# A change to a kernel

A Trainium2 kernel in raw Bass. Each change is traced through the code before it is run; then its result is given, and at the end why.

## The inputs

The reference program's inputs, by name, type and shape:

~~~text
L0_attn_X: float32 [8, 512, 128]
L0_attn_W_in: float32 [128, 4096]
L0_attn_b_in: float32 [4096]
L0_attn_W_out: float32 [1024, 128]
L0_attn_b_out: float32 [128]
L0_ffn_Wr: float32 [48, 128]
L0_ffn_W1: float32 [48, 4, 128, 128]
L0_ffn_b1: float32 [48, 4, 128]
L0_ffn_W2: float32 [48, 4, 128, 32]
L0_ffn_b2: float32 [48, 4, 32]
L1_attn_ln_g: float32 [128]
L1_attn_ln_b: float32 [128]
L1_attn_Wq: float32 [128, 128]
L1_attn_bq: float32 [128]
L1_attn_Wk: float32 [128, 128]
L1_attn_bk: float32 [128]
L1_attn_Wv: float32 [128, 128]
L1_attn_bv: float32 [128]
L1_attn_Wp: float32 [128, 128]
L1_attn_Wo: float32 [128, 128]
L1_attn_bo: float32 [128]
L1_attn_u_bias: float32 [16, 8]
L1_attn_v_bias: float32 [16, 8]
L1_ffn_gate_w: float32 [128, 8]
L1_ffn_w0: float32 [128, 128]
L1_ffn_b0: float32 [128]
L1_ffn_w1: float32 [128, 128]
L1_ffn_b1: float32 [128]
~~~

## The kernel

This version passes the check below. Parts that the changes do not touch are left out, as marked.

~~~python
from collections import deque
from contextlib import ExitStack
import numpy as np
import concourse.bass as bass
from concourse import mybir
ALU = mybir.AluOpType
ACT = mybir.ActivationFunctionType
F32 = mybir.dt.float32
U32 = mybir.dt.uint32
AX_X = mybir.AxisListType.X
P = 128
LN_EPS = 1e-5
POW_EPS = 1e-4
class Line:
    def __init__(self, name, new_sem, in_order=False):
        self.name, self.new_sem, self.in_order, self.last = name, new_sem, in_order, None
        self.queue, self.waited = [], {}
        self.stage("start")
    def stage(self, stage):
        self.sem, self.count = self.new_sem(f"{self.name}_{stage}"), 0
    def wait(self, *tickets):
        for t in tickets:
            if t is None:
                continue
            sem, value = t
            if self.waited.get(sem.name, 0) < value:
                self.waited[sem.name] = value
                self.queue.append(lambda e, s=sem, v=value: e.wait_ge(s, v))
    def do(self, emit, *needs, signal=True):
        self.wait(*needs, self.last if self.in_order else None)
        if not signal:
            self.queue.append(emit)
            return None
        self.count += 1
        sem = self.sem
        self.queue.append(lambda e: emit(e).then_inc(sem, 1))
        self.last = (sem, self.count)
        return self.last
    def dma(self, lane, out, in_, *needs):
        self.wait(*needs)
        lane.total += 16
        self.queue.append(lambda e: e.dma_start(out, in_).then_inc(lane.sem, 16))
        return (lane.sem, lane.total)
    def play(self, engine):
        for step in self.queue:
            step(engine)
class Lane:
    def __init__(self, sem):
        self.sem, self.total = sem, 0
class Machine:
    def __init__(self, nc, ctx):
        self.nc, self.ctx = nc, ctx
        self.pe = Line("pe", self.semaphore)
        self.act = Line("act", self.semaphore)
        self.dve = Line("dve", self.semaphore)
        self.pool = Line("pool", self.semaphore, in_order=True)
        self.sp = Line("sp", self.semaphore)
        self.stage_ctx = None
    def semaphore(self, name):
        return self.ctx.enter_context(self.nc.semaphore(name))
    def lane(self, name):
        return Lane(self.semaphore(name))
    def sb(self, name, shape, dt=F32):
        return self.ctx.enter_context(self.nc.sbuf_tensor(name, shape, dt))
    def stage_sb(self, name, shape, dt=F32):
        return self.stage_ctx.enter_context(self.nc.sbuf_tensor(name, shape, dt))
    def stage(self, name):
        for line in (self.pe, self.act, self.dve, self.pool, self.sp):
            line.stage(name)
    def close_stage(self):
        lines = (self.pe, self.act, self.dve, self.pool)
        last = [(line.sem, line.count) for line in lines if line.count]
        for line in lines + (self.sp,):
            line.wait(*[t for t in last if t[0] is not line.sem])
            line.wait(*[t for t in last if t[0] is line.sem])
    def matmul(self, out, lhsT, rhs, *needs, start=True, stop=True, signal=True):
        return self.pe.do(lambda e: e.matmul(out, lhsT, rhs, start=start, stop=stop), *needs, signal=signal)
    def transpose(self, out, in_, ident, *needs, signal=True):
        return self.pe.do(lambda e: e.transpose(out, in_, ident), *needs, signal=signal)
    def activate(self, out, in_, func, *needs, **kw):
        return self.act.do(lambda e: e.activation(out, in_, func, **kw), *needs)
    def load_table(self, name):
        self.act.do(lambda e: e.preload_act_table_set(name), signal=False)
    def scalar_op(self, line, out, in_, s1, s2, op0, op1, *needs):
        if op1 is None:
            return line.do(lambda e: e.tensor_scalar(out, in_, s1, None, op0), *needs)
        return line.do(lambda e: e.tensor_scalar(out, in_, s1, s2, op0, op1), *needs)
    def tensor_op(self, line, out, a, b, op, *needs):
        return line.do(lambda e: e.tensor_tensor(out, a, b, op), *needs)
    def copy(self, line, out, in_, *needs):
        return line.do(lambda e: e.tensor_copy(out, in_), *needs)
    def memset(self, line, out, value, *needs):
        return line.do(lambda e: e.memset(out, value), *needs)
def make_constants(m):
    k = m.k = {}
    k["ident"], k["ones"] = m.sb("ident", [P, P]), m.sb("ones", [P, P])
    k["eps"] = m.sb("eps_cols", [P, 4])
    a = m.memset(m.pool, k["ident"][:, :], 0.0)
    m.pool.wait(a)
    m.pool.do(lambda e: e.affine_select(out=k["ident"][:, :], in_=k["ident"][:, :], compare_op=ALU.not_equal,
                                        fill=1.0, base=0, pattern=[[-1, P]], channel_multiplier=1))
    m.memset(m.pool, k["ones"][:, :], 1.0)
    m.memset(m.pool, k["eps"][:, 0:1], POW_EPS)
    m.memset(m.pool, k["eps"][:, 1:2], LN_EPS)
    k["ready"] = m.memset(m.pool, k["eps"][:, 2:3], 0.0)
def row_moments(m, x, tmp, n, *needs):
    stats, mv = tmp[0:2]
    for i in range(n):
        t = m.dve.do(lambda e, i=i: e.bn_stats(stats[:, i, :], x[:, i, :]), *needs, *tmp[4])
    m.dve.wait(t)
    for i in range(n):
        t = m.dve.do(lambda e, i=i: e.bn_aggr(mv[:, i, :], stats[:, i, :]))
    return t
def inverse_deviation(m, tmp, n, t):
    _, mv, lg, rstd = tmp[0:4]
    t = m.activate(lg[:, 0:n], mv[:, 0:n, 1], ACT.Ln, t, m.k["ready"], bias=m.k["eps"][:, 1:2])
    return m.activate(rstd[:, 0:n], lg[:, 0:n], ACT.Exp, t, scale=-0.5, bias=m.k["eps"][:, 2:3])
def normalise_rows(m, x, out, tmp, n, t, *needs):
    mv, rstd = tmp[1], tmp[3]
    for i in range(n):
        r = m.scalar_op(m.dve, out[:, i, :], x[:, i, :], mv[:, i, 0:1], rstd[:, i:i + 1],
                        ALU.subtract, ALU.mult, t, *needs)
    tmp[4][:] = [r]
    return r
def ln_buffers(make, name, n):
    return (make(name + "_stats", [P, n, 6]), make(name + "_mv", [P, n, 2]),
            make(name + "_lg", [P, n]), make(name + "_rstd", [P, n]), [])
def distance_attention(m, d, x1):
    B, T, D = d["X"].shape
    H, E = 16, 64
    G = 4
    NG = H // G
    NT = T // P
    sb = m.stage_sb
    k = m.k
    W = sb("a_W_in", [P, 4, H, E])
# ... lines 137 to 143 left out
    X = sb("a_X", [P, 2, NT, D])
    XT = sb("a_XT", [P, T])
    QA = sb("a_QA", [E + 2, 2, G, T])
    KA = sb("a_KA", [E + 2, 2, G, T])
    GT = sb("a_GT", [P, 3, 2, T])
    V = sb("a_V", [P, 2, NT, G, E])
    SQ = sb("a_SQ", [P, 2, 2, T])
    sums_out = sb("a_sums_out", [P, T])
    S = sb("a_S", [P, 2, G, NT, T])
    W2 = sb("a_W2", [P, 2, T])
    WS = sb("a_WS", [P, G, T])
    RR = sb("a_RR", [P, 2, T])
    HT = sb("a_HT", [P, H // 2, T])
    tmp = ln_buffers(sb, "a_ln", NT)
# ... lines 158 to 180 left out
    src = prj_ps[0:E, 0, 0:4 * H].rearrange("p (q o c) -> p o q c", o=2, c=4)
# ... lines 182 to 197 left out
    def prj_bank():
        i = turn["prj"]
        turn["prj"] = 1 - i
        return i, prj_ps[:, i, :], prj_free[i]
    def load_x(b):
        if b < B and b > 0:
            t_x[b % 2] = m.sp.dma(l_x[b % 2], X[:, b % 2, :, :], d["X"][b].rearrange("(n p) d -> p n d", p=P),
                                  x_used.get(b - 2))
    def transpose_x(b):
        i, bank, free = prj_bank()
        for n in range(NT):
            t = m.transpose(bank[:, n * P:(n + 1) * P], X[:, b % 2, n, :], k["ident"][:, :], t_x[b % 2], free,
                            k["ready"], signal=n == NT - 1)
        xT_ready[b] = m.copy(m.dve, XT[:, :], bank, t, xT_used.get(b - 1))
        prj_free[i] = xT_ready[b]
# ... lines 213 to 216 left out
        for part in parts:
# ... lines 218 to 240 left out
        i, bank, free = prj_bank()
        for part in range(2):
# ... lines 243 to 247 left out
        for part, dst in ((0, QA), (1, KA)):
# ... lines 249 to 289 left out
    def weights(u, h):
        s = u % 2
        flat = S[:, s, h, :, :].rearrange("p n t -> p (n t)")
        t = m.activate(flat, flat, ACT.Ln, d2_done[u, h], k["ready"], bias=k["eps"][:, 0:1])
        w_done[u, h] = m.activate(flat, flat, ACT.Exp, t, scale=-2.0, bias=k["eps"][:, 2:3])
    def sum_tiles(u, h):
        s = u % 2
        m.tensor_op(m.pool, W2[:, :, :], S[:, s, h, 0:2, :], S[:, s, h, 2:4, :], ALU.add, w_done[u, h])
        ws_done[u, h] = m.tensor_op(m.pool, WS[:, h, :], W2[:, 0, :], W2[:, 1, :], ALU.add, ws_used[h])
# ... lines 299 to 302 left out
        rows = [slice(0, E), slice(E, P)]
# ... lines 304 to 317 left out
    def divide_pair(u, pr):
        v, c = to_divide[u, pr]
        a = m.activate(RR[:, pr, :], pv_ps[:, 1, :], ACT.Ln, c, rr_used[pr], bias=k["eps"][:, 0:1])
        pv_free[1] = a
        inverse[u, pr] = m.activate(RR[:, pr, :], RR[:, pr, :], ACT.Exp, a, scale=-1.0, bias=k["eps"][:, 2:3])
    def normalise_pair(u, pr):
        ht = HT[:, 2 * (u % NG) + pr, :]
        rr_used[pr] = ht_ready[0] = m.tensor_op(m.dve, ht, ht, RR[:, pr, :], ALU.mult, inverse[u, pr],
                                                to_divide[u, pr][0])
    to_divide, gate_ready, inverse = {}, {}, {}
    rr_used, ht_ready, ws_used, ws_done = [None, None], [None], [None] * G, {}
    def finish_batch(b):
        Y = X[:, b % 2]
        for n in range(NT):
            t_xb = m.tensor_op(m.pool, Y[:, n, :], Y[:, n, :], bo[:, :], ALU.add, t_b, t_x[b % 2], xT_ready[b])
        i, bank, free = prj_bank()
# ... lines 334 to 341 left out
    def normalise_batch(b):
        o = x1[:, b * NT:(b + 1) * NT, :]
        r = x_used[b] = normalise_rows(m, X[:, b % 2], o, tmp, NT, inverse_deviation(m, tmp, NT, moments[0]))
        load_x(b + 2)
        rows = slice(b * T, (b + 1) * T)
        m.sp.dma(out_lane[0], m.x1_dram[rows, :].rearrange("(n p) d -> p n d", p=P), o, r)
        m.sp.dma(out_lane[1], m.acc_dram[0][rows, :].rearrange("(n p) d -> p n d", p=P), o, r)
# ... lines 349 to 357 left out
        now, before, after = u < units, 0 < u <= units, u + 1 < units
# ... lines 359 to 400 left out
def route(m, d, x1):
    E, D = d["Wr"].shape
    T = x1.shape[1] * P
    C = int(1.5 * T / E)
    HALF = T // 2
    k, sb = m.k, m.stage_sb
    assert C == P
    x1T = sb("r_x1T", [P, T])
    Wr = sb("r_Wr", [E, D])
    WrT = sb("r_WrT", [P, 64])
    L = sb("r_L", [P, HALF])
# ... lines 412 to 418 left out
    pick = sb("r_pick", [P, E])
    rows, mx, ex, sm, rs = (sb("r_rows", [E, C]), sb("r_mx", [E, 1]), sb("r_ex", [E, C]), sb("r_sm", [E, 1]),
                            sb("r_rs", [E, 1]))
    ps = m.ps
    mirror = sb("r_mirror", [P, P])
    m.memset(m.pool, mirror[:, :], 0.0)
    t_mirror = m.pool.do(lambda e: e.affine_select(out=mirror[:, :], in_=mirror[:, :], compare_op=ALU.not_equal,
                                                   fill=1.0, base=1 - P, pattern=[[1, P]], channel_multiplier=1))
    lane = m.lane("r_l")
    t_in = m.sp.dma(lane, Wr[:, :], d["Wr"])
    z = m.memset(m.dve, WrT[:, :], 0.0)
    t = m.transpose(ps[0][:, 0, 0:E], Wr[:, :], k["ident"][0:E, 0:E], t_in)
    w = m.copy(m.dve, WrT[:, 0:E], ps[0][:, 0, 0:E], t, z)
    m.memset(m.dve, off[0:64, :], 0.0)
    t_off = m.memset(m.dve, off[64:P, :], float(HALF))
    x1T_ready, free = [], [w, None]
    for q in range(T // 512):
        bank = ps[0][:, q % 2, :]
        for n in range(4):
            t = m.transpose(bank[:, n * P:(n + 1) * P], x1[:, 4 * q + n, :], k["ident"][:, :], free[q % 2],
                            signal=n == 3)
        free[q % 2] = m.copy(m.dve, x1T[:, q * 512:(q + 1) * 512], bank, t)
        x1T_ready.append(free[q % 2])
    for c in range(HALF // 512):
        out = ps[1 + c // 2][:, c % 2, :]
        m.matmul(out[0:64, :], WrT[:, :], x1T[:, c * 512:(c + 1) * 512], w, x1T_ready[-1])
        t = m.matmul(out[64:P, :], WrT[:, :], x1T[:, HALF + c * 512:HALF + (c + 1) * 512])
        last = m.copy(m.dve, L[:, c * 512:(c + 1) * 512], out, t)
    for r in range(C // 8):
        eight = slice(8 * r, 8 * r + 8)
        t = m.dve.do(lambda e, s=eight: e.max(vals[:, s], L[:, :]), last)
        t = m.dve.do(lambda e, s=eight: e.max_index(idx[:, s], vals[:, s], L[:, :]), t)
        last = m.dve.do(lambda e, s=eight: e.match_replace(L[:, :], vals[:, s], L[:, :], -3.0e38), t)
    t = m.copy(m.dve, idxf[:, :], idx[:, :], last)
    t = m.scalar_op(m.dve, idxf[:, :], idxf[:, :], off[:, 0:1], None, ALU.add, None, t, t_off)
    m.transpose(ps[0][:, 0, 0:P], vals[:, :], k["ident"][:, :], t)
    t = m.transpose(ps[0][:, 0, P:2 * P], idxf[:, :], k["ident"][:, :])
    m.copy(m.dve, vT[:, :], ps[0][:, 0, 0:P], t)
    t = m.copy(m.dve, iT[:, :], ps[0][:, 0, P:2 * P])
    m.matmul(ps[3][:, 0, 0:E], mirror[:, :], vT[:, 64:64 + E], t, t_mirror)
    t = m.matmul(ps[3][:, 0, 64:64 + E], mirror[:, :], iT[:, 64:64 + E])
    m.copy(m.dve, vB[:, :], ps[3][:, 0, 0:E], t)
    t = m.copy(m.dve, iB[:, :], ps[3][:, 0, 64:64 + E])
    m.tensor_op(m.dve, ge[:, :], vT[:, 0:E], vB[:, :], ALU.is_ge, t)
    m.tensor_op(m.dve, best[:, :], vT[:, 0:E], vB[:, :], ALU.max)
    t = m.tensor_op(m.dve, dif[:, :], iT[:, 0:E], iB[:, :], ALU.subtract)
    t = m.tensor_op(m.dve, dif[:, :], dif[:, :], ge[:, :], ALU.mult, t)
    t = m.tensor_op(m.dve, pick[:, :], dif[:, :], iB[:, :], ALU.add, t)
    m.routed = m.copy(m.dve, m.token[:, :], pick[:, :], t)
    t = m.transpose(ps[0][0:E, 1, 0:C], best[:, :], k["ident"][:, :], m.routed)
    a = m.copy(m.dve, rows[:, :], ps[0][0:E, 1, 0:C], t)
    t = m.dve.do(lambda e: e.tensor_reduce(mx[:, :], rows[:, :], AX_X, ALU.max), a)
    t = m.scalar_op(m.dve, rows[:, :], rows[:, :], mx[:, 0:1], None, ALU.subtract, None, t)
    t = m.activate(ex[:, :], rows[:, :], ACT.Exp, t, bias=k["eps"][0:E, 2:3], accum_out=sm[:, 0:1])
    t = m.dve.do(lambda e: e.reciprocal(rs[:, :], sm[:, :]), t)
    t = m.scalar_op(m.dve, ex[:, :], ex[:, :], rs[:, 0:1], None, ALU.mult, None, t)
    t = m.transpose(ps[3][:, 1, 0:E], ex[:, :], k["ident"][0:E, 0:E], t)
    m.share_ready = m.copy(m.dve, m.share[:, :], ps[3][:, 1, 0:E], t)
NACC = 4
def experts(m, d):
    E, NS, D, M = d["W1"].shape
    K = d["W2"].shape[3]
    k, sb = m.k, m.stage_sb
    NB = 4
    xg = sb("e_xg", [P, NB, D])
    xgT = sb("e_xgT", [P, NB, P])
    W1 = sb("e_W1", [P, NB, NS, M])
    W2 = sb("e_W2", [P, NB, NS, K])
    b2 = sb("e_b2", [1, NB, NS * K])
    b1r = sb("e_b1r", [P, 2, M])
    b1T = sb("e_b1T", [P, E * NS])
    hT = sb("e_hT", [P, NB, NS, P])
    y = sb("e_y", [P, NACC, NS * K])
    l_b1 = m.lane("e_l_b1")
    l_w = [m.lane(f"e_l_w{i}") for i in range(NB)]
    l_g = [m.lane(f"e_l_g{i}") for i in range(NB)]
    l_s = [m.lane(f"e_l_s{i}") for i in range(NACC)]
    half = E * NS // 2
    t_b1 = m.sp.dma(l_b1, b1r[0:half, :, :], d["b1"].rearrange("e s m -> (e s) m").rearrange("(a r) m -> r a m", a=2))
    for a in range(2):
        t = m.transpose(m.ps[0][:, 0, a * half:(a + 1) * half], b1r[0:half, a, :], k["ident"][0:half, 0:half], t_b1)
    t_b1T = m.copy(m.dve, b1T[:, :], m.ps[0][:, 0, 0:E * NS], t)
    t_w, t_g = {}, {}
    xg_used, w_used, y_sent = {}, {}, {}
    def load(e):
        i = e % NB
        m.sp.wait(w_used.get(e - NB))
        m.sp.dma(l_w[i], W1[:, i, :, :], d["W1"][e].rearrange("s d m -> d s m"))
        m.sp.dma(l_w[i], W2[:, i, :, :], d["W2"][e].rearrange("s m k -> m s k"))
        t_w[e] = m.sp.dma(l_w[i], b2[:, i, :], d["b2"][e].rearrange("(a s) k -> a (s k)", a=1))
        m.pool.wait(m.routed, *m.x1_stored, xg_used.get(e - NB))
        lane = l_g[i]
        lane.total += 16
        m.pool.queue.append(lambda g, e=e, i=i, lane=lane: g.indirect_dma_start(
            xg[:, i, :], None, m.x1_dram[:, :], bass.IndirectOffsetOnAxis(m.token[:, e:e + 1], 0)).then_inc(lane.sem, 16))
        t_g[e] = (lane.sem, lane.total)
    evac = {}
    ps_free = {}
    def transpose_in(e):
        i = e % NB
        bank = m.ps[0][:, e % 2, 0:P]
        t = m.transpose(bank, xg[:, i, :], k["ident"][:, :], t_g[e], ps_free.get(("x", e % 2)), t_b1T)
        xg_used[e] = t
        v = m.copy(m.dve, xgT[:, i, :], bank, t, w_used.get(e - NB))
        ps_free["x", e % 2] = v
        evac[e] = v
    def hidden(e):
        i = e % NB
        bank = m.ps[1][:, e % 2, :]
        for s in range(NS):
            t = m.matmul(bank[:, s * P:(s + 1) * P], W1[:, i, s, :], xgT[:, i, :], t_w[e], evac[e],
                         ps_free.get(("h", e % 2)), signal=s == NS - 1)
        for s in range(NS):
            a = m.activate(hT[:, i, s, :], bank[:, s * P:(s + 1) * P], ACT.Gelu, t, t_b1T, w_used.get(e - NB),
                           bias=b1T[:, e * NS + s:e * NS + s + 1])
        ps_free["h", e % 2] = a
        return a
    def output(e, a):
        i, j = e % NB, e % NACC
        bank = m.ps[2][:, e % 2, 0:NS * K]
        t = m.matmul(bank, k["ones"][0:1, :], b2[:, i, :], t_w[e], ps_free.get(("y", e % 2)), start=True, stop=False,
                     signal=False)
        for s in range(NS):
            t = m.matmul(bank[:, s * K:(s + 1) * K], hT[:, i, s, :], W2[:, i, s, :], a, start=False, stop=s == NS - 1,
                         signal=s == NS - 1)
        w_used[e] = t
        v = m.scalar_op(m.dve, y[:, j, :], bank, m.share[:, e:e + 1], None, ALU.mult, None, t, m.share_ready,
                        y_sent.get(e - NACC))
        ps_free["y", e % 2] = v
        lane = l_s[j]
        m.pool.wait(v, y_sent.get(e - NACC), *m.x1_stored, m.zeroed)
        lane.total += 16
        m.pool.queue.append(lambda g, e=e, j=j, lane=lane: g.indirect_dma_start(
            m.acc_dram[j][:, :], bass.IndirectOffsetOnAxis(m.token[:, e:e + 1], 0), y[:, j, :], None,
            compute_op=ALU.add).then_inc(lane.sem, 16))
        y_sent[e] = (lane.sem, lane.total)
    act_done = {}
    for e in range(NB - 1):
        load(e)
    for e in range(E + 1):
        if e < E:
            transpose_in(e)
            act_done[e] = hidden(e)
        if e > 0:
            output(e - 1, act_done[e - 1])
        if e + NB - 1 < E:
            load(e + NB - 1)
    m.scattered = [y_sent[e] for e in range(E - NACC, E)]
class Joiner:
    def __init__(self, m, x2):
        self.m, self.x2 = m, x2
        sb = m.stage_sb
        self.A = sb("j_A", [P, 1, NACC, 4, P])
        self.tmp = ln_buffers(sb, "j_ln", 4)
        self.lane = m.lane("j_l")
        self.used, self.ready = None, {}
    def steps(self, b, x2_free=None):
        m, NT = self.m, 4
        a = self.A[:, 0]
        m.pool.wait(*m.scattered, self.used)
        for j in range(NACC):
            t = m.pool.dma(self.lane, a[:, j], m.acc_dram[j][b * NT * P:(b + 1) * NT * P, :]
                           .rearrange("(n p) d -> p n d", p=P))
        yield
        u = m.tensor_op(m.dve, a[:, 0], a[:, 0], a[:, 1], ALU.add, t)
        v = m.tensor_op(m.dve, a[:, 2], a[:, 2], a[:, 3], ALU.add)
        t = m.tensor_op(m.dve, a[:, 0], a[:, 0], a[:, 2], ALU.add, u, v)
        t = row_moments(m, a[:, 0], self.tmp, NT, t)
        yield
        t = inverse_deviation(m, self.tmp, NT, t)
        self.used = self.ready[b] = normalise_rows(m, a[:, 0], self.x2[:, b % 3], self.tmp, NT, t, x2_free)
        yield
def relative_attention(m, d, dffn, out):
    B, T, D, H = 8, 512, 128, 16
    DH = D // H
    NT = T // P
    HB = H // 2
    SCALE = float(DH) ** -0.5
    LEFT = [(0, 0, 3), (1, 3, 2), (2, 5, 1)]
    RIGHT = [(0, 0), (1, 1), (2, 2), (0, 3), (1, 4), (0, 5)]
    ROWS = 6 * DH
    BF16 = mybir.dt.bfloat16
    k, sb = m.k, m.stage_sb
    x2 = sb("c_x2", [P, 3, NT, D])
    joiner = Joiner(m, x2)
    ffn = GatedLayers(m, dffn, out)
    Wq, Wk, Wp, Wv, Wo = (sb("c_" + n, [P, D]) for n in ("Wq", "Wk", "Wp", "Wv", "Wo"))
    rows = sb("c_rows", [1, 6, D])
    cols = sb("c_cols", [P, 6])
    bv, bo = sb("c_bv", [P, D]), sb("c_bo", [P, D])
    peT = sb("c_peT", [P, T])
    XN = sb("c_XN", [P, NT, D])
    XNT = sb("c_XNT", [P, T])
    PART = sb("c_PART", [P, 3, 3, T], BF16)
    RES = sb("c_RES", [P, 2, T])
    QU = sb("c_QU", [P, 2, HB, T], BF16)
    QV = sb("c_QV", [P, 2, HB, T], BF16)
    KR = sb("c_KR", [P, 2, HB // 2, T], BF16)
    PR = sb("c_PR", [P, H // 2, T], BF16)
    V = sb("c_V", [P, 2, NT, H, 32])
    fold = sb("c_fold", [P, DH + 1])
    NU, NK = 2, 3
    U = sb("c_U", [P, NU, NT, T + 1])
    SK = sb("c_SK", [P, NK, NT, T])
    TS = sb("c_TS", [P, 2, NT, T])
    MX = sb("c_MX", [P, 2, NT])
    EX = sb("c_EX", [P, 2, NT, T])
    OT = sb("c_OT", [P, T])
    RS = sb("c_RS", [P, NT])
    HD = sb("c_HD", [P, NT, H, DH])
    HDT = sb("c_HDT", [P, T])
    Y = sb("c_Y", [P, NT, D])
    tmp = ln_buffers(sb, "c_ln", NT)
    tmp2 = ln_buffers(sb, "c_ln2", NT)
    u_ps = [m.ps[0][:, 0, :], m.ps[0][:, 1, :]]
    c_ps = [m.ps[1][:, 0, :], m.ps[1][:, 1, :]]
    t_ps = m.ps[2]
    o_ps, j_ps = m.ps[3][:, 0, :], m.ps[3][:, 1, :]
    n_view = j_ps[:, 0:NT * (DH + 1)].rearrange("p (n c) -> p n c", n=NT)
    l_in = m.lane("c_l_in")
    for tile, name in ((Wq, "Wq"), (Wk, "Wk"), (Wp, "Wp"), (Wv, "Wv"), (Wo, "Wo")):
        m.sp.dma(l_in, tile[:, :], d[name])
    for n, name in enumerate(("bq", "bk", None, None, "ln_g", "ln_b")):
        if name:
            m.sp.dma(l_in, rows[:, n, :], d[name].rearrange("(a e) -> a e", a=1))
    m.sp.dma(l_in, rows[:, 2, :], d["u_bias"].rearrange("(a h) e -> a (h e)", a=1))
    m.sp.dma(l_in, rows[:, 3, :], d["v_bias"].rearrange("(a h) e -> a (h e)", a=1))
    m.sp.dma(l_in, bv[:, :], d["bv"].rearrange("(a e) -> a e", a=1).broadcast_to([P, D]))
    m.sp.dma(l_in, bo[:, :], d["bo"].rearrange("(a e) -> a e", a=1).broadcast_to([P, D]))
    t_in = m.sp.dma(l_in, peT[:, :], d["peT"])
    m.memset(m.pool, U[:, :, :, 0:1], 0.0)
    m.memset(m.pool, QU[:, :, :, :], 0.0)
    m.memset(m.pool, QV[:, :, :, :], 0.0)
    m.memset(m.pool, KR[:, :, :, :], 0.0)
    m.memset(m.pool, PR[:, :, :], 0.0)
    m.memset(m.pool, V[:, :, :, :, DH + 1:32], 0.0)
    m.memset(m.pool, V[:, :, :, :, DH:DH + 1], 1.0)
    m.memset(m.pool, fold[:, :], 0.0)
    for q in range(4):
        z = m.pool.do(lambda e, q=q: e.affine_select(
            out=fold[:, :], in_=fold[:, :], compare_op=ALU.not_equal, fill=1.0, base=-32 * q,
            pattern=[[-1, DH + 1]], channel_multiplier=1))
    m.tensor_op(m.dve, rows[:, 2, :], rows[:, 0, :], rows[:, 2, :], ALU.add, t_in)
    t = m.tensor_op(m.dve, rows[:, 3, :], rows[:, 0, :], rows[:, 3, :], ALU.add)
    for n, src in enumerate((2, 3, 1, 4, 5)):
        c = m.matmul(j_ps[:, n:n + 1], rows[:, src, :], k["ones"][0:1, 0:1], t)
    cols_ready = m.copy(m.dve, cols[:, 0:5], j_ps[:, 0:5], c)
    st = {"j": cols_ready, "t": None, "u": [None, None], "c": [None, None], "o": None, "ot": None}
    part_sent = [None]
    stack_lane = m.lane("c_l_parts")
    stack_used = {}
    def split(n, bank, bias, t):
        hi = m.activate(PART[:, n, 0, :], bank, ACT.Identity, t, cols_ready, part_sent[0], bias=bias)
        m.dve.wait(hi, split_used[n % 2])
        left = m.dve.do(lambda e: e.scalar_tensor_tensor(RES[:, n % 2, :], bank, bias, PART[:, n, 0, :],
                                                        ALU.add, ALU.subtract), t)
        mid = m.activate(PART[:, n, 1, :], RES[:, n % 2, :], ACT.Copy, left)
        low = m.tensor_op(m.dve, PART[:, n, 2, :], RES[:, n % 2, :], PART[:, n, 1, :], ALU.subtract, mid)
        split_used[n % 2] = low
        return left, low
    split_used = [None, None]
    def stack_rows(n):
        return m.stack_dram[n].rearrange("(h j e) t -> j h e t", j=6, e=DH)
    def send_parts(n, left, *needs):
        for j, part in enumerate((0, 0, 0, 1, 1, 2) if left else (0, 1, 2, 0, 1, 0)):
            t = m.pool.dma(stack_lane, stack_rows(n)[j], PART[:, n, part, :], *needs)
        return t
    def stack_half(n, half, odd):
        v = m.stack_dram[n].rearrange("(q o r) t -> o r q t", o=2, r=ROWS)[odd]
        return v[:, half * (HB // 2):(half + 1) * (HB // 2), :]
    t = m.matmul(j_ps, Wp[:, :], peT[:, :], t_in, st["j"])
    m.memset(m.dve, cols[:, 5:6], 0.0)
    m.act.wait((m.dve.sem, m.dve.count))
    m.dve.wait((m.dve.sem, m.dve.count))
    left, low = split(2, j_ps, cols[:, 5:6], t)
    st["j"] = left
    part_sent[0] = t = send_parts(2, False, low)
    for odd in range(2):
        v = m.stack_dram[2].rearrange("(q o r) t -> o r q t", o=2, r=ROWS)[odd]
        t = m.pool.dma(stack_lane, PR[64 * odd:64 * odd + ROWS, :, :], v, t, z)
        pr_loaded = t
    sent_read = [t]
    l_store = [m.lane(f"c_l_store{i}") for i in range(NU)]
    l_fetch = [m.lane(f"c_l_fetch{i}") for i in range(NK)]
    l_stack = [m.lane(f"c_l_stack{i}") for i in range(2)]
    stored, fetched, sk_used = {}, {}, {}
    ts_ready, ts_used, ex_ready, pv_done, hd_used = {}, {}, {}, {}, [None]
    stacks, sent, v_ready, users = {}, {}, {}, {}
    def prepare(b):
        x = x2[:, b % 3]
        t = row_moments(m, x, tmp, NT, joiner.ready[b])
        yield
        t = inverse_deviation(m, tmp, NT, t)
        r = normalise_rows(m, x, XN, tmp, NT, t, st.get("xn"))
        yield
        for n in range(NT):
            t = m.transpose(j_ps[:, n * P:(n + 1) * P], XN[:, n, :], k["ident"][:, :], r, st["j"], signal=n == NT - 1)
        st["xn"] = t
        xt = m.scalar_op(m.dve, XNT[:, :], j_ps, cols[:, 3:4], cols[:, 4:5], ALU.mult, ALU.add, t, cols_ready,
                         st.get("xnt"))
        st["j"] = xt
        yield
        t = m.matmul(j_ps, Wq[:, :], XNT[:, :], xt, st["j"])
        _, low = split(0, j_ps, cols[:, 0:1], t)
        st["j"], low = split(1, j_ps, cols[:, 1:2], t)
        send_parts(0, True, low, sent_read[0])
        yield
        send_parts(1, True, low)
        yield
        t = m.matmul(j_ps, Wk[:, :], XNT[:, :], st["j"])
        st["j"], low = split(2, j_ps, cols[:, 2:3], t)
        sent[b] = part_sent[0] = send_parts(2, False, low)
        yield
        for n in range(NT):
            t = m.matmul(j_ps[:, n * P:(n + 1) * P], XNT[:, n * P:(n + 1) * P], Wv[:, :], st["j"])
        st["xnt"] = t
        for n in range(NT):
            v = m.tensor_op(m.dve, V[:, b % 2, n, :, 0:DH], j_ps[:, n * P:(n + 1) * P].rearrange("p (h e) -> p h e", h=H),
                            bv[:, :].rearrange("p (h e) -> p h e", h=H), ALU.add, t, users.get((b - 2, "pv")), z)
        st["j"] = v_ready[b] = v
        yield
    def load_stacks(c):
        b, half = divmod(c, 2)
# ... lines 742 to 752 left out
    def positions(w, n):
        b, h = divmod(w, H)
        c, g = w // HB, h % HB
        i, j2, j = w % NU, w % NK, n % 2
        t = m.matmul(u_ps[j], QV[:, c % 2, g, n * P:(n + 1) * P], PR[:, h // 2, :], stacks[c], pr_loaded, st["u"][j])
        a = st["u"][j] = m.activate(U[:, i, n, 1:T + 1], u_ps[j], ACT.Copy, t, z, stored.get(w - NU))
        if n == NT - 1:
            stack_used[c, "pos"] = t
            stored[w] = m.act.dma(l_store[i], m.shift_dram[j2].rearrange("(n p) c -> p n c", p=P), U[:, i, :, :], a,
                                 fetched.get(w - NK))
    def fetch(w):
        j2 = w % NK
        flat = m.shift_dram[j2].rearrange("a c -> (a c)")[T:T + T * T]
        fetched[w] = m.sp.dma(l_fetch[j2], SK[:, j2, :, :], flat.rearrange("(n p c) -> p n c", p=P, c=T), stored[w],
                              sk_used.get(w - NK))
    def scores(w, n):
        b, h = divmod(w, H)
        c, g = w // HB, h % HB
        i, s, j = w % NK, w % 2, n % 2
        t = m.matmul(c_ps[j], QU[:, c % 2, g, n * P:(n + 1) * P], KR[:, c % 2, g // 2, :], stacks[c], st["c"][j])
        m.dve.wait(t, fetched[w], ts_used.get(w - 2))
        v = st["c"][j] = m.dve.do(lambda e: e.tensor_tensor_reduce(
            TS[:, s, n, :], c_ps[j], SK[:, i, n, :], 1.0, -3.0e38, ALU.add, ALU.max, MX[:, s, n:n + 1]))
        stack_used[c, "content"] = t
        sk_used[w] = v
    def less_max(w):
        s = w % 2
        for n in range(NT):
            v = m.scalar_op(m.dve, TS[:, s, n, :], TS[:, s, n, :], MX[:, s, n:n + 1], None, ALU.subtract, None,
                            sk_used[w])
        ts_ready[w] = v
    def turn_exp(w, half):
        s = w % 2
        for c in range(2):
            jb = 2 * half + c
            for n in range(NT):
                t = m.transpose(t_ps[:, c, n * P:(n + 1) * P], TS[:, s, n, jb * P:(jb + 1) * P], k["ident"][:, :],
                                ts_ready[w], st["t"], signal=n == NT - 1)
        a = m.activate(EX[:, s, 2 * half:2 * half + 2, :], t_ps[:, :, :], ACT.Exp, t, pv_done.get(w - 2),
                       scale=SCALE, bias=k["eps"][:, 2:3])
        st["t"] = a
        ts_used[w] = t
        ex_ready[w] = a
    def apply(w):
        b, h = divmod(w, H)
        for jb in range(NT):
            t = m.matmul(o_ps[32 * jb:32 * jb + 32, :], V[:, b % 2, jb, h, :], EX[:, w % 2, jb, :], ex_ready[w],
                         v_ready[b], st["o"])
        pv_done[w] = users[b, "pv"] = t
        ot_ready[w] = st["o"] = m.copy(m.dve, OT[:, :], o_ps, t, st["ot"])
# ... lines 803 to 816 left out
    def finish(b, hd_ready):
# ... lines 818 to 824 left out
        st["j"] = v = m.copy(m.dve, HDT[:, :], j_ps, t, st.get("hdt"))
        yield
        for n in range(NT):
            t = m.matmul(j_ps[:, n * P:(n + 1) * P], HDT[:, n * P:(n + 1) * P], Wo[:, :], v, st["j"])
        st["hdt"] = t
        st["j"] = v = m.tensor_op(m.dve, Y[:, :, :], j_ps.rearrange("p (n c) -> p n c", n=NT), Y[:, :, :],
                                  ALU.add, t, xb)
        t = row_moments(m, Y, tmp2, NT, v)
        yield
        t = inverse_deviation(m, tmp2, NT, t)
        st["y"] = normalise_rows(m, Y, ffn.x3, tmp2, NT, t, ffn.x3_used)
        yield
        yield from ffn.steps(b, st, j_ps, st["y"])
    x2_used = {}
    tasks = deque()
    def run_pieces(count):
        while tasks and count:
            if next(tasks[0], "end") == "end":
                tasks.popleft()
            else:
                count -= 1
    W = B * H
    LEAD = 3
    m.load_table("natural_log_exp_and_others")
    tasks.extend([joiner.steps(0), prepare(0)])
    run_pieces(-1)
    load_stacks(0)
    for step in range(W + LEAD + 3):
# ... lines 853 to 856 left out
        if new % H == LEAD + 1 and b + 1 < B:
            tasks.extend([joiner.steps(b + 1, x2_used.get(b - 2)), prepare(b + 1)])
        if new % H == H - 2 and b + 1 < B:
            while b + 1 not in v_ready:
# ... lines 861 to 876 left out
        if 0 <= applied < W:
            fold_apply(applied)
        run_pieces(2)
    run_pieces(-1)
class GatedLayers:
    def __init__(self, m, d, out):
        self.m, self.out = m, out
        D, E = d["gate_w"].shape
        self.D, self.E, self.NT = D, E, 4
        NT, sb = self.NT, m.stage_sb
        self.x3, self.x3_used = sb("f_x3", [P, NT, D]), None
        raw = sb("f_raw", [P, 2, D])
        self.WT = sb("f_WT", [P, 2 * D + E])
        self.bb = sb("f_bb", [P, 2 * D])
        self.XT = sb("f_XT", [P, NT, P])
        self.PRE = sb("f_PRE", [P, NT, 2 * D])
        self.LG, self.cmp = sb("f_LG", [P, NT, E]), sb("f_cmp", [P, NT, E])
        self.red, self.inv, self.rank, self.m0, self.m1 = (sb("f_" + n, [P, NT]) for n in
                                                            ("red", "inv", "rank", "m0", "m1"))
        self.coef = sb("f_coef", [P, 2, NT])
        self.Y = sb("f_Y", [P, NT, D])
        self.O = sb("f_O", [P, NT, D])
        self.tmp = ln_buffers(sb, "f_ln", NT)
        self.l_out = m.lane("f_l_out")
        self.sent = self.lg_used = self.xt_used = None
        lane = m.lane("f_l")
        m.sp.dma(lane, raw[:, 0, :], d["w0"])
        m.sp.dma(lane, raw[:, 1, :], d["w1"])
        m.sp.dma(lane, self.WT[:, 2 * D:2 * D + E], d["gate_w"])
        m.sp.dma(lane, self.bb[:, 0:D], d["b0"].rearrange("(a e) -> a e", a=1).broadcast_to([P, D]))
        t_in = m.sp.dma(lane, self.bb[:, D:2 * D], d["b1"].rearrange("(a e) -> a e", a=1).broadcast_to([P, D]))
        for n in range(2):
            t = m.transpose(m.ps[0][:, 0, n * P:(n + 1) * P], raw[:, n, :], m.k["ident"][:, :], t_in)
        self.ready = m.copy(m.dve, self.WT[:, 0:2 * D], m.ps[0][:, 0, 0:2 * D], t)
    def steps(self, b, st, bank, x3_ready):
        m, D, E, NT, k = self.m, self.D, self.E, self.NT, self.m.k
        x3, LG, PRE, Y, coef, red, cmp = self.x3, self.LG, self.PRE, self.Y, self.coef, self.red, self.cmp
        for n in range(NT):
            t = m.transpose(bank[:, n * P:(n + 1) * P], x3[:, n, :], k["ident"][:, :], x3_ready, st["j"],
                            signal=n == NT - 1)
        st["j"] = xt = m.copy(m.dve, self.XT[:, :, :], bank.rearrange("p (n c) -> p n c", n=NT), t, self.xt_used)
        yield
        for n in range(NT):
            ps = bank[:, 0:2 * D + E]
            t = m.matmul(ps, self.XT[:, n, :], self.WT[:, :], xt, self.ready, st["j"])
            m.copy(m.dve, LG[:, n, :], ps[:, 2 * D:2 * D + E], t)
            st["j"] = pre = m.tensor_op(m.dve, PRE[:, n, :], ps[:, 0:2 * D], self.bb[:, :], ALU.add)
            yield
        self.xt_used = t
        def over_experts(col):
            return col.unsqueeze(2).broadcast_to([P, NT, E])
        t = m.dve.do(lambda e: e.tensor_reduce(red[:, :], LG[:, :, :], AX_X, ALU.max), pre)
        lg = m.tensor_op(m.dve, LG[:, :, :], LG[:, :, :], over_experts(red[:, :]), ALU.subtract, t)
        yield
        ex = m.activate(LG[:, :, :], LG[:, :, :], ACT.Exp, lg, bias=k["eps"][:, 2:3])
        a = m.activate(PRE[:, :, :], PRE[:, :, :], ACT.Silu, pre)
        m.load_table("natural_log_exp_and_others")
        yield
        t = m.dve.do(lambda e: e.tensor_reduce(red[:, :], LG[:, :, :], AX_X, ALU.add), ex)
        t = m.dve.do(lambda e: e.reciprocal(self.inv[:, :], red[:, :]), t)
        t = m.tensor_op(m.dve, LG[:, :, :], LG[:, :, :], over_experts(self.inv[:, :]), ALU.mult, t)
        r = m.dve.do(lambda e: e.tensor_reduce(red[:, :], LG[:, :, 1:E], AX_X, ALU.max), t)
        m.tensor_op(m.dve, cmp[:, :, 2:E], LG[:, :, 2:E], LG[:, :, 1:2].broadcast_to([P, NT, E - 2]), ALU.is_gt)
        t = m.tensor_op(m.dve, cmp[:, :, 1], LG[:, :, 0], LG[:, :, 1], ALU.is_ge)
        u = m.tensor_op(m.dve, self.m0[:, :], LG[:, :, 0], red[:, :], ALU.is_ge, r)
        t = m.dve.do(lambda e: e.tensor_reduce(self.rank[:, :], cmp[:, :, 1:E], AX_X, ALU.add), t)
        m.tensor_op(m.dve, coef[:, 0, :], LG[:, :, 0], self.m0[:, :], ALU.mult, u)
        t = m.scalar_op(m.dve, self.m1[:, :], self.rank[:, :], 1.0, None, ALU.is_equal, None, t)
        c = m.tensor_op(m.dve, coef[:, 1, :], LG[:, :, 1], self.m1[:, :], ALU.mult, t)
        yield
        for n in range(NT):
            t = m.scalar_op(m.dve, Y[:, n, :], PRE[:, n, 0:D], coef[:, 0, n:n + 1], None, ALU.mult, None, a, c)
        m.dve.wait(t)
        for n in range(NT):
            t = m.dve.do(lambda e, n=n: e.scalar_tensor_tensor(Y[:, n, :], PRE[:, n, D:2 * D], coef[:, 1, n:n + 1],
                                                              Y[:, n, :], ALU.mult, ALU.add))
        t = self.x3_used = m.tensor_op(m.dve, Y[:, :, :], Y[:, :, :], x3[:, :, :], ALU.add, t)
        yield
        t = row_moments(m, Y, self.tmp, NT, t)
        yield
        t = inverse_deviation(m, self.tmp, NT, t)
        r = normalise_rows(m, Y, self.O, self.tmp, NT, t, self.sent)
        self.sent = m.sp.dma(self.l_out, self.out[b].rearrange("(n p) d -> p n d", p=P), self.O[:, :, :], r)
        m.final = self.sent
        yield
def two_layers_kernel(nc, ins, out):
    B, T, D = ins["L0_attn_X"].shape
    rows = B * T
    NTT = rows // P
    def part(prefix):
        return {n[len(prefix):]: ap for n, ap in ins.items() if n.startswith(prefix)}
    with ExitStack() as ctx:
        m = Machine(nc, ctx)
        m.ps = [ctx.enter_context(nc.psum_tensor(f"ps{i}", [P, 2, 512], F32)) for i in range(4)]
        m.x1_dram = nc.dram_tensor("x1_dram", (rows, D), F32, kind="Internal").ap()
        m.acc_dram = [nc.dram_tensor(f"acc_dram{j}", (rows, D), F32, kind="Internal").ap() for j in range(NACC)]
        m.shift_dram = [nc.dram_tensor(f"shift_dram{j}", (T, T + 1), F32, kind="Internal").ap() for j in range(3)]
        m.stack_dram = [nc.dram_tensor(f"stack_dram{j}", (16 * 48, T), mybir.dt.bfloat16, kind="Internal").ap()
                        for j in range(3)]
        make_constants(m)
        m.token = m.sb("token", [P, 48], U32)
        m.share = m.sb("share", [P, 48])
        with ExitStack() as x1_ctx:
            xA = x1_ctx.enter_context(nc.sbuf_tensor("x_a", [P, NTT, D], F32))
            zeros = x1_ctx.enter_context(nc.sbuf_tensor("zeros", [P, D], F32))
            z = m.memset(m.pool, zeros[:, :], 0.0)
            l_zero = m.lane("l_zero")
            for j in range(1, NACC):
                for q in range(NTT // 4):
                    m.zeroed = m.sp.dma(l_zero, m.acc_dram[j][q * 4 * P:(q + 1) * 4 * P, :]
                                        .rearrange("(p n) d -> p n d", p=P), zeros[:, :].unsqueeze(1).broadcast_to([P, 4, D]), z)
            with ExitStack() as m.stage_ctx:
                m.stage("dist")
                distance_attention(m, part("L0_attn_"), xA)
                m.close_stage()
            with ExitStack() as m.stage_ctx:
                m.stage("route")
                route(m, part("L0_ffn_"), xA)
                m.close_stage()
            with ExitStack() as m.stage_ctx:
                m.stage("experts")
                experts(m, part("L0_ffn_"))
                m.close_stage()
        with ExitStack() as m.stage_ctx:
            m.stage("rel")
            relative_attention(m, dict(part("L1_attn_"), peT=ins["peT"]), part("L1_ffn_"), out)
            m.sp.wait(m.final)
        with nc.Block() as block:
            block.sync(lambda e: m.sp.play(e))
            block.gpsimd(lambda e: m.pool.play(e))
            block.scalar(lambda e: m.act.play(e))
            block.vector(lambda e: m.dve.play(e))
            block.tensor(lambda e: m.pe.play(e))
_INS = ["L0_attn_X", "L0_attn_W_in", "L0_attn_b_in", "L0_attn_W_out", "L0_attn_b_out", "L0_ffn_Wr", "L0_ffn_W1",
        "L0_ffn_b1", "L0_ffn_W2", "L0_ffn_b2", "L1_attn_ln_g", "L1_attn_ln_b", "L1_attn_Wq", "L1_attn_bq",
        "L1_attn_Wk", "L1_attn_bk", "L1_attn_Wv", "L1_attn_bv", "L1_attn_Wp", "L1_attn_Wo", "L1_attn_bo",
        "L1_attn_u_bias", "L1_attn_v_bias", "L1_ffn_gate_w", "L1_ffn_w0", "L1_ffn_b0", "L1_ffn_w1", "L1_ffn_b1"]
def position_table(length, width):
    pos = np.arange(length, dtype=np.float32)[:, None]
    div = np.exp(np.arange(0, width, 2, dtype=np.float32) * np.float32(-np.log(10000.0) / width)).astype(np.float32)
    ang = (pos * div).astype(np.float32)
    pe = np.stack([np.sin(ang), np.cos(ang)], axis=-1).reshape(length, width).astype(np.float32)
    return np.ascontiguousarray(pe.T)
def kernel(**inputs):
    import concourse.bacc as _bacc
    from concourse.bass_utils import run_bass_kernel_spmd as _run
    nc = _bacc.Bacc("TRN2", target_bir_lowering=False, num_devices=1)
    arrays, args = {}, {}
    for name in _INS:
        a = np.ascontiguousarray(inputs[name])
        arrays[f"in_{name}"] = a
        args[name] = nc.dram_tensor(f"in_{name}", a.shape, mybir.dt.from_np(a.dtype), kind="ExternalInput").ap()
    shape = tuple(inputs["L0_attn_X"].shape)
    peT = position_table(shape[1], shape[2])
    arrays["in_peT"] = peT
    args["peT"] = nc.dram_tensor("in_peT", peT.shape, F32, kind="ExternalInput").ap()
    out = nc.dram_tensor("out", shape, F32, kind="ExternalOutput").ap()
# ... lines 1034 to 1037 left out
~~~

## The check

Each version is built for the chip and then run in the instruction-level simulator with its race detector on. The run must end, and the outputs must be finite and agree with the reference within bounds. A version can fail by a data race, a semaphore race, a deadlock, NaN or inf, wrong values, a read of memory that it has not written, or a refusal by the build. The simulator fills memory that was never written with NaN and refuses most reads of bytes that still belong to an earlier tile.

## Change 1, to the kernel above

~~~diff
--- before.py
+++ after.py
@@ -475,11 +475,11 @@
     t = m.transpose(ps[3][:, 1, 0:E], ex[:, :], k["ident"][0:E, 0:E], t)
     m.share_ready = m.copy(m.dve, m.share[:, :], ps[3][:, 1, 0:E], t)
 NACC = 4
-def experts(m, d):
+def experts(m, d, beside):
     E, NS, D, M = d["W1"].shape
     K = d["W2"].shape[3]
     k, sb = m.k, m.stage_sb
-    NB = 4
+    NB = 8
     xg = sb("e_xg", [P, NB, D])
     xgT = sb("e_xgT", [P, NB, P])
     W1 = sb("e_W1", [P, NB, NS, M])
@@ -500,12 +500,14 @@
     t_b1T = m.copy(m.dve, b1T[:, :], m.ps[0][:, 0, 0:E * NS], t)
     t_w, t_g = {}, {}
     xg_used, w_used, y_sent = {}, {}, {}
-    def load(e):
+    def load_weights(e):
         i = e % NB
         m.sp.wait(w_used.get(e - NB))
         m.sp.dma(l_w[i], W1[:, i, :, :], d["W1"][e].rearrange("s d m -> d s m"))
         m.sp.dma(l_w[i], W2[:, i, :, :], d["W2"][e].rearrange("s m k -> m s k"))
         t_w[e] = m.sp.dma(l_w[i], b2[:, i, :], d["b2"][e].rearrange("(a s) k -> a (s k)", a=1))
+    def gather(e):
+        i = e % NB
         m.pool.wait(m.routed, *m.x1_stored, xg_used.get(e - NB))
         lane = l_g[i]
         lane.total += 16
@@ -554,16 +556,25 @@
         y_sent[e] = (lane.sem, lane.total)
     act_done = {}
     for e in range(NB - 1):
-        load(e)
+        load_weights(e)
+    yield
+    for e in range(NB - 1):
+        gather(e)
+    transpose_in(0)
     for e in range(E + 1):
+        if e + 1 < E:
+            transpose_in(e + 1)
         if e < E:
-            transpose_in(e)
             act_done[e] = hidden(e)
         if e > 0:
             output(e - 1, act_done[e - 1])
         if e + NB - 1 < E:
-            load(e + NB - 1)
+            load_weights(e + NB - 1)
+            gather(e + NB - 1)
+        if e == NB:
+            beside()
     m.scattered = [y_sent[e] for e in range(E - NACC, E)]
+    yield
 class Joiner:
     def __init__(self, m, x2):
         self.m, self.x2 = m, x2
@@ -588,7 +599,7 @@
         t = inverse_deviation(m, self.tmp, NT, t)
         self.used = self.ready[b] = normalise_rows(m, a[:, 0], self.x2[:, b % 3], self.tmp, NT, t, x2_free)
         yield
-def relative_attention(m, d, dffn, out):
+def relative_attention(m, d, dffn, out, x1):
     B, T, D, H = 8, 512, 128, 16
     DH = D // H
     NT = T // P
@@ -599,16 +610,11 @@
     ROWS = 6 * DH
     BF16 = mybir.dt.bfloat16
     k, sb = m.k, m.stage_sb
-    x2 = sb("c_x2", [P, 3, NT, D])
-    joiner = Joiner(m, x2)
-    ffn = GatedLayers(m, dffn, out)
     Wq, Wk, Wp, Wv, Wo = (sb("c_" + n, [P, D]) for n in ("Wq", "Wk", "Wp", "Wv", "Wo"))
     rows = sb("c_rows", [1, 6, D])
     cols = sb("c_cols", [P, 6])
     bv, bo = sb("c_bv", [P, D]), sb("c_bo", [P, D])
     peT = sb("c_peT", [P, T])
-    XN = sb("c_XN", [P, NT, D])
-    XNT = sb("c_XNT", [P, T])
     PART = sb("c_PART", [P, 3, 3, T], BF16)
     RES = sb("c_RES", [P, 2, T])
     QU = sb("c_QU", [P, 2, HB, T], BF16)
@@ -617,19 +623,7 @@
     PR = sb("c_PR", [P, H // 2, T], BF16)
     V = sb("c_V", [P, 2, NT, H, 32])
     fold = sb("c_fold", [P, DH + 1])
-    NU, NK = 2, 3
-    U = sb("c_U", [P, NU, NT, T + 1])
-    SK = sb("c_SK", [P, NK, NT, T])
-    TS = sb("c_TS", [P, 2, NT, T])
-    MX = sb("c_MX", [P, 2, NT])
-    EX = sb("c_EX", [P, 2, NT, T])
-    OT = sb("c_OT", [P, T])
-    RS = sb("c_RS", [P, NT])
-    HD = sb("c_HD", [P, NT, H, DH])
-    HDT = sb("c_HDT", [P, T])
-    Y = sb("c_Y", [P, NT, D])
-    tmp = ln_buffers(sb, "c_ln", NT)
-    tmp2 = ln_buffers(sb, "c_ln2", NT)
+    ffn = GatedLayers(m, dffn, out)
     u_ps = [m.ps[0][:, 0, :], m.ps[0][:, 1, :]]
     c_ps = [m.ps[1][:, 0, :], m.ps[1][:, 1, :]]
     t_ps = m.ps[2]
@@ -646,7 +640,6 @@
     m.sp.dma(l_in, bv[:, :], d["bv"].rearrange("(a e) -> a e", a=1).broadcast_to([P, D]))
     m.sp.dma(l_in, bo[:, :], d["bo"].rearrange("(a e) -> a e", a=1).broadcast_to([P, D]))
     t_in = m.sp.dma(l_in, peT[:, :], d["peT"])
-    m.memset(m.pool, U[:, :, :, 0:1], 0.0)
     m.memset(m.pool, QU[:, :, :, :], 0.0)
     m.memset(m.pool, QV[:, :, :, :], 0.0)
     m.memset(m.pool, KR[:, :, :, :], 0.0)
@@ -658,11 +651,13 @@
         z = m.pool.do(lambda e, q=q: e.affine_select(
             out=fold[:, :], in_=fold[:, :], compare_op=ALU.not_equal, fill=1.0, base=-32 * q,
             pattern=[[-1, DH + 1]], channel_multiplier=1))
+    yield
     m.tensor_op(m.dve, rows[:, 2, :], rows[:, 0, :], rows[:, 2, :], ALU.add, t_in)
     t = m.tensor_op(m.dve, rows[:, 3, :], rows[:, 0, :], rows[:, 3, :], ALU.add)
     for n, src in enumerate((2, 3, 1, 4, 5)):
-        c = m.matmul(j_ps[:, n:n + 1], rows[:, src, :], k["ones"][0:1, 0:1], t)
+        c = m.matmul(j_ps[:, n:n + 1], rows[:, src, :], k["ones"][0:1, 0:1], t, m.share_ready)
     cols_ready = m.copy(m.dve, cols[:, 0:5], j_ps[:, 0:5], c)
+    ffn.turn_weights(o_ps)
     st = {"j": cols_ready, "t": None, "u": [None, None], "c": [None, None], "o": None, "ot": None}
     part_sent = [None]
     stack_lane = m.lane("c_l_parts")
@@ -698,6 +693,27 @@
         t = m.pool.dma(stack_lane, PR[64 * odd:64 * odd + ROWS, :, :], v, t, z)
         pr_loaded = t
     sent_read = [t]
+    yield
+    sb = m.stage_sb
+    x2 = sb("c_x2", [P, 3, NT, D])
+    joiner = Joiner(m, x2)
+    XN = sb("c_XN", [P, NT, D])
+    XNT = sb("c_XNT", [P, T])
+    NU, NK = 2, 3
+    U = sb("c_U", [P, NU, NT, T + 1])
+    SK = sb("c_SK", [P, NK, NT, T])
+    TS = x1.rearrange("p (s n r) d -> p s n (r d)", s=2, n=NT)
+    MX = sb("c_MX", [P, 2, NT])
+    EX = sb("c_EX", [P, 2, NT, T])
+    OT = sb("c_OT", [P, T])
+    RS = sb("c_RS", [P, NT])
+    HD = sb("c_HD", [P, NT, H, DH])
+    HDT = sb("c_HDT", [P, T])
+    Y = sb("c_Y", [P, NT, D])
+    tmp = ln_buffers(sb, "c_ln", NT)
+    tmp2 = ln_buffers(sb, "c_ln2", NT)
+    ffn.place_buffers()
+    z = m.memset(m.pool, U[:, :, :, 0:1], 0.0)
     l_store = [m.lane(f"c_l_store{i}") for i in range(NU)]
     l_fetch = [m.lane(f"c_l_fetch{i}") for i in range(NK)]
     l_stack = [m.lane(f"c_l_stack{i}") for i in range(2)]
@@ -883,11 +899,25 @@
         self.m, self.out = m, out
         D, E = d["gate_w"].shape
         self.D, self.E, self.NT = D, E, 4
-        NT, sb = self.NT, m.stage_sb
-        self.x3, self.x3_used = sb("f_x3", [P, NT, D]), None
-        raw = sb("f_raw", [P, 2, D])
+        sb = m.stage_sb
+        self.raw = raw = sb("f_raw", [P, 2, D])
         self.WT = sb("f_WT", [P, 2 * D + E])
         self.bb = sb("f_bb", [P, 2 * D])
+        lane = m.lane("f_l")
+        m.sp.dma(lane, raw[:, 0, :], d["w0"])
+        m.sp.dma(lane, raw[:, 1, :], d["w1"])
+        m.sp.dma(lane, self.WT[:, 2 * D:2 * D + E], d["gate_w"])
+        m.sp.dma(lane, self.bb[:, 0:D], d["b0"].rearrange("(a e) -> a e", a=1).broadcast_to([P, D]))
+        self.loaded = m.sp.dma(lane, self.bb[:, D:2 * D], d["b1"].rearrange("(a e) -> a e", a=1).broadcast_to([P, D]))
+    def turn_weights(self, bank):
+        m, D = self.m, self.D
+        for n in range(2):
+            t = m.transpose(bank[:, n * P:(n + 1) * P], self.raw[:, n, :], m.k["ident"][:, :], self.loaded)
+        self.ready = m.copy(m.dve, self.WT[:, 0:2 * D], bank[:, 0:2 * D], t)
+    def place_buffers(self):
+        m, D, E, NT = self.m, self.D, self.E, self.NT
+        sb = m.stage_sb
+        self.x3, self.x3_used = sb("f_x3", [P, NT, D]), None
         self.XT = sb("f_XT", [P, NT, P])
         self.PRE = sb("f_PRE", [P, NT, 2 * D])
         self.LG, self.cmp = sb("f_LG", [P, NT, E]), sb("f_cmp", [P, NT, E])
@@ -899,15 +929,6 @@
         self.tmp = ln_buffers(sb, "f_ln", NT)
         self.l_out = m.lane("f_l_out")
         self.sent = self.lg_used = self.xt_used = None
-        lane = m.lane("f_l")
-        m.sp.dma(lane, raw[:, 0, :], d["w0"])
-        m.sp.dma(lane, raw[:, 1, :], d["w1"])
-        m.sp.dma(lane, self.WT[:, 2 * D:2 * D + E], d["gate_w"])
-        m.sp.dma(lane, self.bb[:, 0:D], d["b0"].rearrange("(a e) -> a e", a=1).broadcast_to([P, D]))
-        t_in = m.sp.dma(lane, self.bb[:, D:2 * D], d["b1"].rearrange("(a e) -> a e", a=1).broadcast_to([P, D]))
-        for n in range(2):
-            t = m.transpose(m.ps[0][:, 0, n * P:(n + 1) * P], raw[:, n, :], m.k["ident"][:, :], t_in)
-        self.ready = m.copy(m.dve, self.WT[:, 0:2 * D], m.ps[0][:, 0, 0:2 * D], t)
     def steps(self, b, st, bank, x3_ready):
         m, D, E, NT, k = self.m, self.D, self.E, self.NT, self.m.k
         x3, LG, PRE, Y, coef, red, cmp = self.x3, self.LG, self.PRE, self.Y, self.coef, self.red, self.cmp
@@ -976,30 +997,34 @@
         make_constants(m)
         m.token = m.sb("token", [P, 48], U32)
         m.share = m.sb("share", [P, 48])
-        with ExitStack() as x1_ctx:
-            xA = x1_ctx.enter_context(nc.sbuf_tensor("x_a", [P, NTT, D], F32))
-            zeros = x1_ctx.enter_context(nc.sbuf_tensor("zeros", [P, D], F32))
-            z = m.memset(m.pool, zeros[:, :], 0.0)
-            l_zero = m.lane("l_zero")
-            for j in range(1, NACC):
-                for q in range(NTT // 4):
-                    m.zeroed = m.sp.dma(l_zero, m.acc_dram[j][q * 4 * P:(q + 1) * 4 * P, :]
-                                        .rearrange("(p n) d -> p n d", p=P), zeros[:, :].unsqueeze(1).broadcast_to([P, 4, D]), z)
+        x1 = m.sb("x1", [P, NTT, D])
+        zeros = m.sb("zeros", [P, D])
+        z = m.memset(m.pool, zeros[:, :], 0.0)
+        l_zero = m.lane("l_zero")
+        for j in range(1, NACC):
+            for q in range(NTT // 4):
+                m.zeroed = m.sp.dma(l_zero, m.acc_dram[j][q * 4 * P:(q + 1) * 4 * P, :]
+                                    .rearrange("(p n) d -> p n d", p=P),
+                                    zeros[:, :].unsqueeze(1).broadcast_to([P, 4, D]), z)
+        with ExitStack() as m.stage_ctx:
+            m.stage("dist")
+            distance_attention(m, part("L0_attn_"), x1)
+            m.close_stage()
+        with ExitStack() as m.stage_ctx:
+            m.stage("route")
+            relative = relative_attention(m, dict(part("L1_attn_"), peT=ins["peT"]), part("L1_ffn_"), out, x1)
+            next(relative)
+            layer_ctx = m.stage_ctx
             with ExitStack() as m.stage_ctx:
-                m.stage("dist")
-                distance_attention(m, part("L0_attn_"), xA)
+                experts_run = experts(m, part("L0_ffn_"), lambda: next(relative))
+                next(experts_run)
+                route(m, part("L0_ffn_"), x1)
+                m.stage("experts")
+                next(experts_run)
                 m.close_stage()
-            with ExitStack() as m.stage_ctx:
-                m.stage("route")
-                route(m, part("L0_ffn_"), xA)
-                m.close_stage()
-            with ExitStack() as m.stage_ctx:
-                m.stage("experts")
-                experts(m, part("L0_ffn_"))
-                m.close_stage()
-        with ExitStack() as m.stage_ctx:
+            m.stage_ctx = layer_ctx
             m.stage("rel")
-            relative_attention(m, dict(part("L1_attn_"), peT=ins["peT"]), part("L1_ffn_"), out)
+            next(relative, None)
             m.sp.wait(m.final)
         with nc.Block() as block:
             block.sync(lambda e: m.sp.play(e))
~~~

### Trace

1. The diff, hunk by hunk.
 - `experts` gains `beside` and becomes a generator; `NB` goes 4 to 8, growing the e_ ring buffers and lanes.
 - `load` splits into `load_weights` (sp) and `gather` (pool). The first `yield` follows the b1 code and seven weight loads.
 - `transpose_in` runs one trip ahead on ps[0]; `beside()` runs at e == 8.
 - `relative_attention` becomes a generator taking `x1`: part one allocates, loads and memsets; part two does the bias columns, gate weights and position split on ps[3]; part three allocates the rest. `TS` becomes a view of `x1`.
 - The column matmuls gain a wait on `m.share_ready`.
 - `GatedLayers` splits into `__init__`, `turn_weights(o_ps)` and `place_buffers`; the weight transposes move from ps[0] to ps[3].
 - The top level makes x1 and zeros permanent, drops the close between route and experts, and runs in this order: relative part one, experts part one, route, the rest of experts, relative part three.

2. Allocation. `stage_sb` reads `self.stage_ctx` at each call. During `next(experts_run)` and `route` that is the inner stack; afterwards `m.stage_ctx = layer_ctx` sends part three to the outer one. Part two, called inside the inner stack, makes only a lane. No buffer lands in the wrong stack.

3. Space at the relative stage's peak, per partition, taking a gate width of 8. Permanent: 512+512+16+192+192+16384+512 = 18320. Part one is about 90716 (PART 9216, RES 4096, QU, QV and V 16384 each, KR and PR 8192 each, the rest small). Part three is about 97344 (U 16416, SK 24576, EX 16384, A 8192, x2 6144). The sum is about 206380 against about 208 KiB. The old layout had TS (16384) here without x1 and zeros (16896), so growth is 512 bytes. It fits.

4. `TS = x1.rearrange("p (s n r) d -> p s n (r d)", s=2, n=NT)`: 32 tiles = 2·4·4, and r·d = 4·128 = 512 = T, contiguous. Who still reads x1 when `scores` writes TS? The x1 stores are waited on by pool in `gather` through `*m.x1_stored`. The joiner's loads issue later on pool, and DVE waits for them in `steps`. The PE reads in route lie before the experts close. Ordered.

5. U's memset in part three waits for no scatter. Could it hit `e_y`? The b1 layout and the 512-column bank suggest NS = 4, M = 128, K = 32. Then e_y starts at 4096+4096+16384+4096+4096+1024+768+16384 = 50944 in the inner region. U spans 18592 to 35008 there. Disjoint; SK, which does cover e_y, is filled by `fetch`, which hangs on `stored` and so on the joiner's wait for `m.scattered`. With this size the question closes.

6. Semaphores. Every ticket is made earlier in program order than its wait: `m.routed` before `gather`, `m.share_ready` before `beside`. Pool at trip 8 waits on `low`, whose DVE, ACT and PE producers were emitted just before. No cycle appears. `z` rebinds to the U memset; pool is `in_order=True` and `last` survives `stage`, so the new ticket also covers the earlier memsets.

7. Expert rings. At e = 0, `transpose_in(1)` needs gather 1, issued among gathers 0 to 6. At e = 1, weights 8 go to slot 0 after `w_used[0]`, set by `output(0)` in that trip; gather 8 waits on `xg_used[0]`. At e = 41, `load_weights(48)` is skipped. At e = 47 no further transpose is emitted, and e = 48 only does `output(47)`. Bank ps[0][:, e % 2] is guarded by `ps_free["x", e % 2]`. These hold.

8. PSUM in part two. Experts uses ps[0] to ps[2]; part two uses ps[3]. Route's last reader of ps[3] is the copy behind `m.share_ready`, and the first column matmul waits on it; `turn_weights` follows on the PE queue. Ordered.

9. PSUM around the first `yield` of `experts`. The b1 code stands before that yield, so it now runs before route. PE writes `m.transpose(m.ps[0][:, 0, a * half:(a + 1) * half], ...)` with `t_b1`, and DVE reads it: `t_b1T = m.copy(m.dve, b1T[:, :], m.ps[0][:, 0, 0:E * NS], t)`.
 The next PE instructions are in route: `t = m.transpose(ps[0][:, 0, 0:E], Wr[:, :], k["ident"][0:E, 0:E], t_in)`. This writes columns 0:48 of the same bank.

10. Does anything make PE wait for the DVE copy first? The one need is `t_in`, the DMA of Wr on lane `r_l`. That DMA sits on sp behind 21 weight loads, whose only wait is `m.sp.wait(w_used.get(e - NB))`, with None for e = 0 to 6. Sp therefore never waits for DVE there. `z`, the WrT memset, is needed by the copy into WrT, not by the transpose. `PE` is not `in_order` and in any case waits only on itself. The consumers of `t_b1T` are `transpose_in` and `hidden`, both later in PE or ACT order than the Wr transpose.

11. Did a close order this before? In the old order, route's bank use came first, and `m.close_stage()` after route made PE wait on DVE before the b1 transposes. The new order removes that close and reverses the two uses. The close after `distance_attention` is emitted before the b1 copy, so it cannot cover it. Lines 412 to 418 of route are left out; they sit among buffer declarations and the diff does not alter them.

12. Consequence. PE may write ps[0] bank 0 while DVE reads columns 0:192 of it. The Trainium skill's PSUM page says a TensorE write and a VectorE access in one bank and quadrant at once collide, whatever the columns, and that the hardware does not arbitrate. Here even the bytes overlap, columns 0:48. The long sp queue may make the copy finish first in time, but that is timing and not a semaphore edge.

13. The remaining handover, route to experts. `transpose_in(1)` writes ps[0][:, 1], last read by the `rows` copy. PE's final route transpose waits on a chain starting from that copy, so the queue has passed it. The same holds for ps[1] and ps[2], whose logits copies precede `m.routed`.

14. Weighing. Space, rings, tickets, the TS overlay and ps[3] hold. The unordered pair is the DVE copy into b1T against PE's Wr transpose in ps[0] bank 0, absent an edge on every schedule. A race detector should report it before any value is compared. The forecast is a data race.

Verdict before the run: it fails with a data race (chance of passing: 7 in 100).

### Result

The version failed with a data race.

~~~text
PsumBankConflict: PSUM bank conflict (core 0): PE WRITE(ps0) and the earlier DVE READ(ps0) both use PSUM bank 0, partitions 0-31, and nothing orders them: the earlier instruction is DVE instruction #1044 and engine PE is only synchronized with DVE instructions through #1043.
Prior Instruction I-8500 : DVE TensorCopy wait:S[pe_route]>=2 out=[dt.float32@e_b1T_set:[[192, 128], [1, 192]]] in=[dt.float32@ps0_set:[[1024, 128], [1, 192]]]  update:S[dve_route]++1
Current Instruction I-15319 :  PE Matmult wait:S[r_l]>=16 out=[dt.float32@ps0_set:[[1024, 128], [1, 48]]] in=[dt.float32@ident_set:[[128, 48], [1, 48]], dt.float32@r_Wr_set:[[128, 48], [1, 128]]] start_tensor_calc=True stop_tensor_calc=True is_transpose=True tile_size=(64, 128) tile_position=(0, 0)  update:S[pe_route]++1
Prior Instruction Traceback:
  File
~~~

## Trying a fix

Steps 9 to 12 found it: DVE instruction #1044, I-8500, is the copy into e_b1T, and I-15319 is the Wr transpose, waiting only for S[r_l]>=16. The traceback is cut. The repair can give that transpose the copy's ticket.

~~~diff
--- before.py
+++ after.py
@@ -428,5 +428,5 @@
     t_in = m.sp.dma(lane, Wr[:, :], d["Wr"])
     z = m.memset(m.dve, WrT[:, :], 0.0)
-    t = m.transpose(ps[0][:, 0, 0:E], Wr[:, :], k["ident"][0:E, 0:E], t_in)
+    t = m.transpose(ps[0][:, 0, 0:E], Wr[:, :], k["ident"][0:E, 0:E], t_in, m.b1_turned)
     w = m.copy(m.dve, WrT[:, 0:E], ps[0][:, 0, 0:E], t, z)
     m.memset(m.dve, off[0:64, :], 0.0)
@@ -498,5 +498,5 @@
     for a in range(2):
         t = m.transpose(m.ps[0][:, 0, a * half:(a + 1) * half], b1r[0:half, a, :], k["ident"][0:half, 0:half], t_b1)
-    t_b1T = m.copy(m.dve, b1T[:, :], m.ps[0][:, 0, 0:E * NS], t)
+    m.b1_turned = t_b1T = m.copy(m.dve, b1T[:, :], m.ps[0][:, 0, 0:E * NS], t)
     t_w, t_g = {}, {}
     xg_used, w_used, y_sent = {}, {}, {}
~~~

The PE queue now waits for the bias copy before it writes bank 0 again. That copy needs only the earlier bias transposes, so no cycle arises, and no buffer or semaphore is added. Other PSUM handovers trace as ordered. The remaining risk is a later fault that this race hid, in the TS overlay, the part placed inside the experts loop, or left-out lines; it is moderate against a closed first fault. Chance of passing: 80 in 100.

The patched version passed the check.

The run confirms that the missing edge was the fault the check reported; the patched version was not run on a chip. The patch cures it: PE waits on the semaphore of the copy that reads the bank. It gives up only the freedom to start the Wr transpose before that copy ends, and no part of the change. `m.pe.wait(t_b1T)` before the first `yield` of `experts` would supply the same order.

## Why change 1 failed

The PSUM page of the Trainium skill gives the rule: a PE write and a DVE access in one bank and quadrant must be ordered. Before the change, route used the bank first and `m.close_stage()` stood between route and the b1 code. A chip would be harmed too if the two accesses met: the page gives PSUM_COLLISION and wrong data without arbitration, and the bytes themselves overlap. How often the long sp queue would keep them apart has not been tried.

The trace in hindsight. Steps 9 to 11 decided it. Recounted, 7 × 3 = 21 weight loads precede Wr on sp; step 3's sums (18320, 90716) and step 5's 50944 also hold. The message's widths 192 and 48 confirm NS = 4. Step 3's gate width of 8 is that of `L1_ffn_gate_w` in the input list. The patched version's pass settles the open doubt on space, which the build decides, and, for the simulator only, those on the `TS` overlay of x1, U's memset and the ps[3] handover, since the patch changes none of those lines. Step 11 set aside left-out lines of route; the message shows that they add no such edge.

To carry over. When code is hoisted ahead of a stage and the stage-closing wait between them is dropped, list each PSUM bank and quadrant both use and find, for the new order, the semaphore wait or chain of waits that makes the next access by one engine follow the last access by another. Here that is the PE write after the DVE read; the same holds for ScalarE and for reads against reads.
